# Graph transformer layer with two graph convolutions, linear attention and expert mixing

A Trainium2 kernel in raw Bass, and a series of changes to it. Each change is traced through the code, then its result is given.

The kernel handles 6250 nodes in 49 windows of 128 rows, first normalising all tiles and building degrees and attention sums, then running two graph-convolution layers. In each window the tensor engine adds 32 static message matmuls and a variable rest into `acc` in PSUM bank 0, starting from an identity matmul on `hself`, and the vector engine reads the sum out with scale and bias. Attention and a feed-forward mixer fill the gaps of the first layer; gating and eight experts fill those of the second. The sync engine streams tiles between DRAM and fixed SBUF buffers such as `u1`, `u2` and `hself`. The engines are ordered by named semaphores, and in the window loops the awaited counts grow with the window index.

## The inputs

The reference program's inputs, by name, type and shape:

~~~text
x: float32 [6250, 256]
src: int32 [200000]
dst: int32 [200000]
edge_weight: float32 [200000]
L0_gnn_ln6_g: float32 [256]
L0_gnn_ln6_b: float32 [256]
L0_gnn_W6: float32 [256, 256]
L0_gnn_b6: float32 [256]
L0_gnn_ln7_g: float32 [256]
L0_gnn_ln7_b: float32 [256]
L0_gnn_W7: float32 [256, 256]
L0_gnn_b7: float32 [256]
L0_gnn_Wp: float32 [256, 256]
L0_gnn_bp: float32 [256]
L0_mix_Wq: float32 [256, 256]
L0_mix_Wk: float32 [256, 256]
L0_mix_Wv: float32 [256, 256]
L0_mix_Wm: float32 [256, 256]
L0_mix_W1: float32 [512, 512]
L0_mix_W2: float32 [512, 256]
L0_mix_g1: float32 [256]
L0_mix_b1: float32 [256]
L0_mix_g2: float32 [256]
L0_mix_b2: float32 [256]
L0_ffn_Wg: float32 [256, 8]
L0_ffn_bg: float32 [8]
L0_ffn_W1: float32 [8, 256, 512]
L0_ffn_b1: float32 [8, 512]
L0_ffn_W2: float32 [8, 512, 256]
L0_ffn_b2: float32 [8, 256]
~~~

## The kernel

This version passes the check below. Parts that the changes do not touch are left out, as marked.

~~~python
from contextlib import ExitStack
import numpy as np
import concourse.bass as bass
from concourse import mybir
ALU = mybir.AluOpType
ACT = mybir.ActivationFunctionType
AX = mybir.AxisListType
F32 = mybir.dt.float32
I32 = mybir.dt.int32
BF16 = mybir.dt.bfloat16
F16 = mybir.dt.float16
P = 128
N_NODES, N_EDGES, D = 6250, 200000, 256
KB = D // P
W = -(-N_NODES // P)
NCH = -(-N_EDGES // P)
U = 4
PIECES = 8
STATIC = U * PIECES
SLOTS = 16
EARLY = 2, 1
RU = 2
NCOL = -(-(NCH + STATIC + 2 * U) // 8) * 8
RB = -(-NCH // P)
REST_FROM = NCOL
HEADS, HD = 8, 32
HPB = P // HD
NE, HID = 8, 512
HBLK = HID // P
EW_COLS = NE * (KB * HID + HBLK * D)
EW_STEP = -(-EW_COLS // W // 8) * 8
Z_UP, W_UP, H_UP = 1024.0, 1024.0, 256.0
HALVES = ((0, 0), (0, 1), (1, 0))
EPS = 1e-5
ATT_EPS = 1e-6
Q, QN = 4, P // 4
PARTS = 3
XG = 7
H_ACT = 4 * XG
RSQRT_BITS = 0x5F3759DF
NEWTON = 3
LN_LINKS = 5 + 3 * NEWTON
WEIGHT_LOADS = 20
N_CONSTS = 16
assert W % 2 == 1 and W % XG == 0 and Q * W <= 256
class Chain:
    def __init__(self, eng, sem, per, turn):
        self.eng, self.sem, self.per, self.turn, self.n = eng, sem, per, turn, 0
    def link(self, ins):
        self.n += 1
        ins.then_inc(self.sem, 1)
        self.eng.wait_ge(self.sem, self.turn * self.per + self.n)
def gps_kernel(nc, x, src_cols, dst_cols, ew_cols, dst_rows, vecs, W6T, W7T, WpT, Wq, Wk, Wv, Wm, W1, W2,
               ln_cols, mix_cols, Wg, bg, eW, eb1, eb2, out):
    with ExitStack() as ctx:
        def sb(name, shape, dt=F32):
            return ctx.enter_context(nc.sbuf_tensor(name, shape, dt))
        sems = {}
        class Sems:
            def __getitem__(self, name):
                if name not in sems:
                    sems[name] = ctx.enter_context(nc.semaphore(name))
                return sems[name]
        s = Sems()
        dve_, act_, pe_, pool_, sp_ = nc.vector, nc.scalar, nc.tensor, nc.gpsimd, nc.sync
        xn_d = nc.dram_tensor("xn_d", [(W + 1) * P, D], F32).ap()
        h1_d = nc.dram_tensor("h1_d", [(W + 2) * P, D], F32).ap()
        h2_d = nc.dram_tensor("h2_d", [(W + 2) * P, D], F32).ap()
        x1_d = nc.dram_tensor("x1_d", [(W + 1) * P, D], F32).ap()
        r_d = nc.dram_tensor("r_d", [(W + 1) * P, D], F32).ap()
        def rows(table, block):
            return table[bass.ds(block * P, P), :]
# ... lines 73 to 129 left out
        bank = [ctx.enter_context(nc.psum_tensor(f"bank{i}", [P, 512], F32)) for i in range(8)]
        def half(b, n=P):
            return bank[b][:, 0:KB * n].rearrange("p (k n) -> p k n", k=KB)
        acc = bank[0][:, 0:D]
        def wide(b):
            return bank[b][:, 0:D]
        def col(ap, shape):
            return ap.to_broadcast(shape)
# ... lines 138 to 147 left out
            def __init__(self, flat, at, end):
                self.flat, self.at, self.end = flat, at, end
            def take(self, n, dt=F32):
                words = n if dt == F32 else -(-n // 2)
                piece = self.flat[:, self.at:self.at + words]
                self.at += words
                assert self.at <= self.end
                return piece if dt == F32 else piece.bitcast(dt)
# ... lines 156 to 172 left out
        def first_column(eng, w):
            return eng.value_load(tab[0:1, 0, bass.ds(w, 1)], min_val=0, max_val=NCH)
        def end_column(eng, layer, w):
            end = eng.value_load(tab[0:1, 1, bass.ds(w, 1)], min_val=STATIC + 1, max_val=NCOL - RU + 1)
            off = eng.value_load(tab[0:1, 2 + layer, bass.ds(w, 1)], min_val=0, max_val=(2 * W + 1) * NCOL)
            return end, off
        def rest_table(eng, layer, w):
            n = eng.value_load(tab[0:1, 4, bass.ds(w, 1)], min_val=RU, max_val=NCOL)
            base = eng.value_load(tab[0:1, 5 + layer, bass.ds(w, 1)], min_val=0, max_val=2 * W * NCOL)
            return n, base
        @block.sync
        def _(sp):
# ... lines 185 to 194 left out
            for i in range(5):
                sp.dma_start(vec[:, i, :], vecs[i:i + 1, :].to_broadcast([P, D])).then_inc(s["weights_in"], 16)
                n += 1
            with nc.allow_non_contiguous_dma(reason="a few columns"):
# ... lines 199 to 206 left out
            sp.wait_ge(s["consts"], N_CONSTS)
            for table, b in ((xn_d, W), (h1_d, 0), (h1_d, W + 1), (h2_d, W + 1), (x1_d, W), (r_d, 0)):
                sp.dma_start(rows(table, b), zero_tile[:, :]).then_inc(s["blank_out"], 16)
            def tile(t, b):
                r0 = sp.snap(t * P) if not isinstance(t, int) else t * P
                sp.wait_ge(s["xn_done"], t + 1)
                sp.dma_start(xn_d[bass.ds(r0, P), :], t_b[b][:, :]).then_inc(s[f"xn_out{b}"], 16)
            tile(0, 0)
            with sp.Fori(0, (W - 1) // 2) as p:
# ... lines 216 to 218 left out
            for q in range(Q):
                sp.dma_start(dis[q * QN:(q + 1) * QN, 1:W + 1], dis_q[:, q, :]).then_inc(s["dis_in"], 16)
            for n in range(W // XG):
                mine = n % 2 == 0
                g = n // 2 if mine else H_ACT // XG + n // 2
                sp.wait_ge(s["h_dve" if mine else "h_act"], (n // 2 + 1) * XG)
                sp.dma_start(h1_d[(g * XG + 1) * P:((g + 1) * XG + 1) * P, :].rearrange("(t p) d -> p t d", p=P),
                             xh[:, g * XG:(g + 1) * XG, :]).then_inc(s["h1_out"], 16)
            sp.wait_ge(s["blank_out"], 16 * 6)
# ... lines 228 to 230 left out
                sp.wait_ge(s[f"xn_out{b}"], 16 * ((W + 1 - b) // 2))
            sp.sem_inc(s["table1"], 1)
            sp.dma_start(hself[:, :], rows(h1_d, 1)).then_inc(s["self_in"], 16)
            sp.dma_start(u1[:, :], rows(xn_d, 0)).then_inc(s["xn_in"], 16)
            with sp.Fori(0, W) as w:
                here, after, after2 = sp.snap(w * P), sp.snap((w + 1) * P), sp.snap((w + 2) * P)
                piece = sp.snap(w * EW_STEP)
                sp.wait_ge(s["ew_low"], w)
                sp.dma_start(ew_in[:, :], eW[:, bass.ds(piece, EW_STEP)]).then_inc(s["experts_in"], 16)
                sp.wait_ge(s["self_used"], w + 1)
                sp.dma_start(hself[:, :], h1_d[bass.ds(after2, P), :]).then_inc(s["self_in"], 16)
                sp.wait_ge(s["r_done"], w)
                sp.dma_start(u2[:, :], x[bass.ds(here, P), :]).then_inc(s["x_again"], 16)
                sp.wait_ge(s["xn1_tp"], w + 1)
                sp.wait_ge(s["xn_kept"], w + 1)
                sp.dma_start(u1[:, :], xn_d[bass.ds(after, P), :]).then_inc(s["xn_in"], 16)
                sp.wait_ge(s["h2_done"], w + 1)
                sp.dma_start(h2_d[bass.ds(here, P), :], u4[:, :]).then_inc(s["h2_out"], 16)
                sp.wait_ge(s["x1_done"], w + 1)
                sp.dma_start(x1_d[bass.ds(here, P), :], u5[:, :]).then_inc(s["x1_out"], 16)
                sp.wait_ge(s["r_done"], w + 1)
                sp.dma_start(r_d[bass.ds(after, P), :], u6[:, :]).then_inc(s["r_out"], 16)
            sp.wait_ge(s["h2_done"], W + 1)
            sp.dma_start(rows(h2_d, W), u4[:, :]).then_inc(s["h2_out"], 16)
            sp.wait_ge(s["h2_out"], 16 * (W + 1))
            sp.wait_ge(s["x1_out"], 16 * W)
            sp.wait_ge(s["r_out"], 16 * W)
            sp.wait_ge(s["self_in"], 16 * (W + 1))
            sp.wait_ge(s["xn_in"], 16 * (W + 1))
            sp.sem_inc(s["table2"], 1)
            sp.dma_start(hself[:, :], rows(h2_d, 1)).then_inc(s["self2_in"], 16)
            sp.dma_start(u1[:, :], rows(x1_d, 0)).then_inc(s["x1_in"], 16)
            def out_tile(w):
                sp.wait_ge(s["facc"], (NE + 1) * (w + 1))
                sp.dma_start(rows(out, w), u8[:, :]).then_inc(s["out_stored"], 16)
            def r_tile(w):
                sp.wait_ge(s["x3_done"], w)
                sp.dma_start(u2[:, :], rows(r_d, w)).then_inc(s["r_in"], 16)
            with sp.Fori(0, W) as w:
                here, nxt, nxt2 = sp.snap(w * P), sp.snap((w + 1) * P), sp.snap((w + 2) * P)
                sp.wait_ge(s["x3_done"], w)
                sp.dma_start(u2[:, :], r_d[bass.ds(here, P), :]).then_inc(s["r_in"], 16)
                sp.wait_ge(s["self2_used"], w + 1)
                sp.dma_start(hself[:, :], h2_d[bass.ds(nxt2, P), :]).then_inc(s["self2_in"], 16)
                sp.wait_ge(s["x2_done"], w + 2)
                sp.dma_start(u1[:, :], x1_d[bass.ds(nxt, P), :]).then_inc(s["x1_in"], 16)
                sp.wait_ge(s["facc"], (NE + 1) * (w + 1))
                sp.dma_start(out[bass.ds(here, P), :], u8[:, :]).then_inc(s["out_stored"], 16)
            r_tile(W)
            out_tile(W)
            out_tile(W + 1)
            sp.wait_ge(s["out_stored"], 16 * (W + 2))
# ... lines 283 to 285 left out
        def _(pool):
            c = s["consts"]
            n = 0
            def const(ins):
                nonlocal n
                n += 1
                ins.then_inc(c, 1)
            const(pool.memset(ident[:, :], 0.0))
            const(pool.memset(ones_row[:, :], 1.0))
            const(pool.memset(zero_tile[:, :], 0.0))
            const(pool.memset(headmask[:, :], 1.0))
            const(pool.memset(valid[:, :], 1.0))
            const(pool.memset(lowtri[:, :, :], 1.0))
            const(pool.iota(iota_p[:, :], [[1, P]], channel_multiplier=0, allow_small_or_imprecise_dtypes=True))
            const(pool.iota(iota_q[:, :], [[1, Q * W]], channel_multiplier=0, allow_small_or_imprecise_dtypes=True))
            const(pool.memset(win_first[:, W:W + 1], 0.0))
            const(pool.iota(win_first[:, 0:W], [[P, W]], channel_multiplier=0, allow_small_or_imprecise_dtypes=True))
            const(pool.iota(chunk_id[:, :], [[P, RB]], channel_multiplier=1, allow_small_or_imprecise_dtypes=True))
            pool.wait_ge(c, n)
            const(pool.affine_select(out=ident[:, :], in_=ident[:, :], compare_op=ALU.not_equal, fill=1.0, base=0,
# ... lines 306 to 350 left out
        def _(act):
            act.wait_ge(s["consts"], N_CONSTS)
            def xn_tile(t, b, p):
                act.wait_ge(s[f"xn_out{b}"], 16 * p)
                act.wait_ge(s["xn_tp"], t)
                act.activation(t_b[b][:, :], xh[:, bass.ds(t, 1), :], ACT.Identity, scale=rstd_all[:, bass.ds(t, 1)],
                               bias=shift_all[:, bass.ds(t, 1)]).then_inc(s["xn_done"], 1)
            def turned(t):
                act.wait_ge(s["xn_tp"], t + 1)
                act.wait_ge(s["h_ps"], t)
                act.copy(xT[:, :, :], half(1)).then_inc(s["xT_set"], 1)
# ... lines 362 to 383 left out
            with act.Fori(H_ACT, W) as t:
                act.activation(xh[:, bass.ds(t, 1), :], xh[:, bass.ds(t, 1), :], ACT.Copy,
                               scale=dis[:, bass.ds(t + 1, 1)]).then_inc(s["h_act"], 1)
            def next_h(w):
                act.wait_ge(s["z1_tp"], w + 1)
                act.wait_ge(s["h7_ps"], w)
                act.copy(zT[:, :, :], half(1)).then_inc(s["z1T_set"], 1)
            def next_h_scaled(w):
                act.wait_ge(s["h7_ps"], w + 1)
                act.wait_ge(s["h2_out"], 16 * w)
                act.activation(u4[:, :], wide(7), ACT.Copy, scale=dis[:, bass.ds(w, 1)]).then_inc(s["h2_done"], 1)
            with act.Fori(0, W) as w:
                act.wait_ge(s["xn1_tp"], w + 1)
                act.wait_ge(s["hh_ps"], w)
                act.copy(xT[:, :, :], half(5)).then_inc(s["xn1T_set"], 1)
                act.wait_ge(s["q_min"], w + 1)
                act.activation(t_a[1][:, :], t_a[0][:, :], ACT.Exp).then_inc(s["q_exp"], 1)
                act.wait_ge(s["x1_done"], w)
                act.copy(xn_keep[:, :], u1[:, :]).then_inc(s["xn_kept"], 1)
                act.wait_ge(s["experts_in"], 16 * (w + 1))
                act.activation(ew_part[0][:, bass.ds(w * EW_STEP, EW_STEP)], ew_in[:, :], ACT.Copy,
# ... lines 405 to 410 left out
                act.wait_ge(s["mn_tp"], w + 1)
                act.copy(nT[:, :, :], half(5)).then_inc(s["mnT_set"], 1)
                act.wait_ge(s["hh_ps"], w + 1)
                act.wait_ge(s["y1_ps"], w)
# ... lines 415 to 420 left out
            act.wait_ge(s["y1_ps"], W)
            def window2(w, epilogue=True):
                act.wait_ge(s["zn_set"], w)
                act.wait_ge(s["hid_ps"], NE * w)
# ... lines 425 to 450 left out
        def inv_sqrt(dve, ch, v, minus_half, y, t):
            dve.tensor_scalar(minus_half, v, -0.5, None, ALU.mult)
            ch.link(dve.tensor_scalar(y.bitcast(I32), v.bitcast(I32), 1, None, ALU.arith_shift_right))
            ch.link(dve.tensor_scalar(y.bitcast(I32), y.bitcast(I32), -1.0, float(RSQRT_BITS), ALU.mult, ALU.add))
            for _ in range(NEWTON):
                ch.link(dve.tensor_tensor(t, y, y, ALU.mult))
                ch.link(dve.tensor_tensor(t, t, minus_half, ALU.mult))
                ch.link(dve.scalar_tensor_tensor(out=y, in0=t, scalar=1.5, in1=y, op0=ALU.add, op1=ALU.mult))
        def layer_norm(dve, ch, *tiles):
            n = len(tiles)
            for i, (xin, _) in enumerate(tiles):
                last = dve.bn_stats(st[:, 6 * i:6 * i + 6], xin)
            ch.link(last)
            dve.sem_inc(s["dve_gate"], 1)
            for i in range(n):
                last = dve.bn_aggr(mv[:, 2 * i:2 * i + 2], st[:, 6 * i:6 * i + 6])
            ch.link(last)
            var, minus_half, rs, tmp = (rstd[:, i * n:(i + 1) * n] for i in range(4))
            ch.link(dve.tensor_scalar(var, mv[:, 0:2 * n].rearrange("p (i a) -> p i a", a=2)[:, :, 1], EPS, None, ALU.add))
            inv_sqrt(dve, ch, var, minus_half, rs, tmp)
            return [dve.tensor_scalar(xout, xin, mv[:, 2 * i:2 * i + 1], rs[:, i:i + 1], ALU.subtract, ALU.mult)
                    for i, (xin, xout) in enumerate(tiles)]
        @block.vector
        def _(dve):
# ... lines 475 to 553 left out
            def stat(i):
                return st_all[:, :, i]
# ... lines 556 to 572 left out
            dve.wait_ge(s["tab_set"], 7)
            def degrees(t, b, lo, next_first=False):
                mine = iota_qb[:, bass.ds(t * Q, Q)]
                if not isinstance(t, int):
# ... lines 577 to 604 left out
            def degrees_read(t):
                dve.wait_ge(s["deg_ps"], t + 1)
                dve.tensor_reduce(deg_q[:, bass.ds(t * Q, Q)],
                                  bank[0][0:QN, 0:PARTS * Q].rearrange("p (a q) -> p q a", a=PARTS), AX.X,
                                  ALU.add).then_inc(s["deg_read"], 1)
            def keys_low(t):
                dve.wait_ge(s["k_ps"], t + 1)
                dve.wait_ge(s["k_exp"], t)
                dve.tensor_scalar(u2[:, :], wide(3), 0.0, None, ALU.min).then_inc(s["k_min"], 1)
# ... lines 614 to 647 left out
            with dve.Fori(0, H_ACT) as t:
                row = xh[:, bass.ds(t, 1), :].rearrange("p a b -> p (a b)")
                dve.tensor_scalar(row, row, dis[:, bass.ds(t + 1, 1)], None, ALU.mult).then_inc(s["h_dve"], 1)
            dve.wait_ge(s["kv_acc"], W)
            for k in range(KB):
# ... lines 653 to 658 left out
            def scatter_group(v, k, first):
                dve.wait_ge(s["main_used"], v + k * U + U)
                slot = k * U % SLOTS
                dve.tensor_copy(idx_s[:, slot:slot + U], src_row[:, bass.ds(first + k * U, U)]).then_inc(s["idx_set"], U)
                for j in range(U):
                    c = first + (k * U + j)
                    m = dve.tensor_scalar(ss[:, slot + j, :], iw[:, :], dst_f[:, bass.ds(c, 1)],
                                          ew[:, bass.ds(c, 1)], ALU.is_equal, ALU.mult)
                m.then_inc(s["main_set"], U)
            def scatter_rest(lo, end, off):
                with dve.Fori(lo + STATIC, end, RU) as col0:
                    dve.wait_ge(s["rest_used"], col0 + off + RU)
                    dve.tensor_copy(idx_r[:, :], src_row[:, bass.ds(col0, RU)]).then_inc(s["idx_rest_set"], RU)
                    for j in range(RU):
                        m = dve.tensor_scalar(sr[:, j, :], iw_rest[:, :], dst_f[:, bass.ds(col0 + j, 1)],
                                              ew[:, bass.ds(col0 + j, 1)], ALU.is_equal, ALU.mult)
                    m.then_inc(s["rest_set"], RU)
            def set_window(layer, w, node_w):
                dve.tensor_scalar(iw[:, :], iota_p[:, :], win_first[:, bass.ds(node_w, 1)], None,
                                  ALU.add).then_inc(s["iw_set"], 1)
                dve.wait_ge(s["iw_set"], layer * W + w + 1)
            def set_rest(layer, w):
                dve.tensor_scalar(iw_rest[:, :], iota_p[:, :], win_first[:, bass.ds(w, 1)], None,
                                  ALU.add).then_inc(s["iw_rest_set"], 1)
                dve.wait_ge(s["iw_rest_set"], layer * W + w + 1)
# ... lines 684 to 688 left out
            def window1(w, last=False):
# ... lines 690 to 692 left out
                for k in range(PIECES):
                    if k == 3:
                        end, off = end_column(dve, 0, w)
                        first, v_next = first_column(dve, w + 1), (w + 1) * STATIC
                    if k == 5:
                        dve.wait_ge(s["main_set"], v + STATIC)
                        set_window(0, w + 1, w + 1)
                        scatter_group(v_next, 0, first)
                        set_rest(0, w)
                        scatter_rest(lo, end, off)
                    if k == 6:
                        scatter_group(v_next, 1, first)
                    if k == 1:
                        dve.wait_ge(s["q_ps"], w + 1)
                        dve.tensor_scalar(t_a[0][:, :], wide(2), 0.0, None, ALU.min).then_inc(s["q_min"], 1)
                        dve.wait_ge(s["q_exp"], w + 1)
                        dve.wait_ge(s["nd_ps"], w)
                        dve.scalar_tensor_tensor(out=t_b[0][:, :], in0=wide(2), scalar=0.0, in1=t_a[1][:, :],
                                                 op0=ALU.max, op1=ALU.add).then_inc(s["q_done"], 1)
                    if k == 2:
                        dve.wait_ge(s["nd_ps"], w + 1)
                        nd = half(3, P + HPB)
                        tc.link(dve.tensor_scalar(zden[:, :, :], nd[:, :, P:P + HPB], ATT_EPS, None, ALU.add))
                        tc.link(dve.reciprocal(zrec[:, :, :], zden[:, :, :]))
                        dve.wait_ge(s["msg_tp"], w)
                        for kb in range(KB):
                            m = dve.tensor_tensor(
                                u8[:, kb * P:(kb + 1) * P].rearrange("p (h d) -> p h d", h=HPB),
                                nd[:, kb, 0:P].rearrange("p (h d) -> p h d", h=HPB),
                                zrec[:, kb, :].unsqueeze(2).to_broadcast([P, HPB, HD]), ALU.mult)
                        m.then_inc(s["msg_done"], 1)
                    if k == 4:
                        dve.wait_ge(s["m_ps"], w + 1)
                        layer_norm(dve, tc, (wide(4), u7[:, :]))[0].then_inc(s["mn_done"], 1)
                    if k == 6:
                        dve.wait_ge(s["x_again"], 16 * (w + 1))
                        dve.wait_ge(s["xn_kept"], w + 1)
                        tc.link(dve.tensor_tensor(t_c[0][:, :], xn_keep[:, :], u2[:, :], ALU.add))
                        tc.link(dve.tensor_tensor(t_c[0][:, :], t_c[0][:, :], vec[:, 5, :], ALU.add))
                    if k == 5:
                        piece = bass.ds(w * EW_STEP, EW_STEP)
                        dve.wait_ge(s["ew_high"], w + 1)
                        dve.scalar_tensor_tensor(out=ew_part[1][:, piece], in0=ew_in[:, :], scalar=W_UP,
                                                 in1=ew_part[0][:, piece], op0=ALU.mult,
                                                 op1=ALU.subtract).then_inc(s["ew_low"], 1)
                    if k + 5 < PIECES:
                        scatter_group(v, k + 5, lo)
                scatter_group(v_next, 2, first)
                dve.wait_ge(s["rest_used"], end + off + RU)
                dve.scalar_tensor_tensor(out=t_b[1][:, :], in0=acc, scalar=dis[:, bass.ds(w + 1, 1)], in1=vec[:, 0, :],
                                         op0=ALU.mult, op1=ALU.add).then_inc(s["acc_read"], 1)
                scatter_group(v_next, 3, first)
                dve.wait_ge(s["acc_read"], w + 1)
                dve.wait_ge(s["x1_out"], 16 * w)
                dve.scalar_tensor_tensor(out=u5[:, :], in0=t_b[1][:, :], scalar=0.0, in1=xn_keep[:, :], op0=ALU.max,
                                         op1=ALU.add).then_inc(s["x1_done"], 1)
                dve.wait_ge(s["x1_done"], w + 1)
                dve.wait_ge(s["z1_tp"], w + 1)
                dve.wait_ge(s["y1_ps"], w + 1)
# ... lines 752 to 754 left out
                if not last:
                    scatter_group(v_next, 4, first)
                tc.link(dve.tensor_tensor(t_c[1][:, :], t_c[1][:, :], vec[:, 3, :], ALU.mult))
                dve.wait_ge(s["r_out"], 16 * w)
                dve.tensor_tensor(u6[:, :], t_c[1][:, :], t_c[0][:, :], ALU.add).then_inc(s["r_done"], 1)
                assert tc.n == tc.per, tc.n
            with dve.Fori(0, W - 1) as w:
                window1(w)
            window1(W - 1, last=True)
            dve.wait_ge(s["x1_out"], 16 * W)
            dve.wait_ge(s["r_out"], 16 * W)
# ... lines 766 to 773 left out
            def add_expert(w, e):
                dve.wait_ge(s["y_ps"], NE * w + e + 1 + 2)
                dve.wait_ge(s["facc"], (NE + 1) * w + 1 + e)
                dve.scalar_tensor_tensor(out=u8[:, :], in0=wide((7, 5)[e % 2]), scalar=mask_c[:, e:e + 1], in1=u8[:, :],
                                         op0=ALU.mult, op1=ALU.add).then_inc(s["facc"], 1)
            def hidden_low(w, e):
                dve.wait_ge(s["h_high"], NE * w + e + 1)
                dve.scalar_tensor_tensor(out=hT_part[e % 2][1][:, :, :], in0=hT[e % 2][:, :, :], scalar=H_UP,
                                         in1=hT_part[e % 2][0][:, :, :], op0=ALU.mult,
                                         op1=ALU.subtract).then_inc(s["h_low"], 1)
            def window2(w, msgs=True, epilogue=True):
                dve.wait_ge(s["zc_high"], w + 1)
                dve.scalar_tensor_tensor(out=nT_part[1][:, :, :], in0=zT[:, :, :], scalar=Z_UP, in1=nT_part[0][:, :, :],
                                         op0=ALU.mult, op1=ALU.subtract).then_inc(s["zc_set"], 1)
                if msgs:
                    lo = first_column(dve, w)
                    v = (W + w) * STATIC
# ... lines 791 to 796 left out
                for k in range(PIECES):
                    if k:
                        hidden_low(w, k - 1)
                    if msgs and k == 6:
                        set_rest(1, w)
                        scatter_rest(lo, end, off)
                    if k > 1:
                        add_expert(w, k - 2)
                    if msgs and k + 4 < PIECES:
                        scatter_group(v, k + 4, lo)
                    if msgs and k == 3:
                        end, off = end_column(dve, 1, w)
                        first, v_next = first_column(dve, w + 1), (W + w + 1) * STATIC
                    if msgs and k == 5:
                        dve.wait_ge(s["main_set"], v + STATIC)
                        set_window(1, w + 1, w + 1)
                        scatter_group(v_next, 0, first)
                    if msgs and k == 6:
                        scatter_group(v_next, 1, first)
                    if msgs and k == 7:
                        scatter_group(v_next, 2, first)
                    if epilogue and k == 1:
                        dve.wait_ge(s["p_ps"], w + 1)
                        dve.wait_ge(s["r_in"], 16 * (w + 1))
# ... lines 821 to 823 left out
                        layer_norm(dve, tc, (u4[:, :], u5[:, :]))[0].then_inc(s["z3_done"], 1)
                    if epilogue and k == 4:
                        dve.wait_ge(s["g_ps"], w + 1)
                        tc.link(dve.tensor_tensor(lg[:, :], bank[3][:, 0:NE], bgr[:, :], ALU.add))
# ... lines 828 to 834 left out
                        dve.tensor_scalar(mask_n[:, :], rank[:, :], 2.0, None, ALU.is_lt).then_inc(s["mask_done"], 1)
                    if epilogue and k == 6:
                        dve.wait_ge(s["b2_ps"], w + 1)
                        dve.wait_ge(s["facc"], (NE + 1) * w + 1)
                        dve.tensor_tensor(u6[:, :], wide(4), u4[:, :], ALU.add).then_inc(s["x3b_done"], 1)
                if epilogue:
                    assert tc.n == tc.per, tc.n
                hidden_low(w, NE - 1)
                add_expert(w, NE - 2)
                if msgs:
                    dve.wait_ge(s["rest_used"], end + off + RU)
                    dve.scalar_tensor_tensor(out=u7[:, :], in0=acc, scalar=dis[:, bass.ds(w + 1, 1)], in1=vec[:, 1, :],
                                             op0=ALU.mult, op1=ALU.add).then_inc(s["acc2_read"], 1)
                    scatter_group(v_next, 3, first)
                    dve.wait_ge(s["acc2_read"], w + 1)
                    dve.wait_ge(s["x1_in"], 16 * (w + 1))
                    dve.wait_ge(s["x2_tp"], w + 1)
                    dve.scalar_tensor_tensor(out=u3[:, :], in0=u7[:, :], scalar=0.0, in1=u1[:, :], op0=ALU.max,
                                             op1=ALU.add).then_inc(s["x2_done"], 1)
                add_expert(w, NE - 1)
            with dve.Fori(0, W) as w:
                window2(w)
            window2(W, msgs=False)
            window2(W + 1, msgs=False, epilogue=False)
        @block.tensor
        def _(pe):
            pe.sem_inc(s["main_used"], SLOTS)
            pe.sem_inc(s["rest_used"], REST_FROM + RU)
            pe.sem_inc(s["rest_set"], REST_FROM)
# ... lines 864 to 866 left out
            pe.wait_ge(s["weights_in"], 16 * WEIGHT_LOADS)
            def mm(out_ap, lhsT, rhs, first, last, **kw):
                return pe.matmul(out_ap, lhsT, rhs, start=first, stop=last, **kw)
            for i, wt in enumerate((w6, w7)):
                for k in range(KB):
                    m = mm(bank[1 + i][0:1, 0:D], lncol[:, 2 * i + 1, k:k + 1], wt[:, k, :], k == 0, k == KB - 1)
                m.then_inc(s["shift_ps"], 1)
            for j in range(HBLK):
                for k in range(KB):
                    m = mm(bank[3][:, j:j + 1], w1[:, KB + k, j * P:(j + 1) * P], mixcol[:, 1, k:k + 1], k == 0,
                           k == KB - 1)
            m.then_inc(s["shift_ps"], 1)
            for k in range(KB):
                mm(bank[5 + k][:, 0:P + 1], zero_tile[:, 0:P], zero_tile[:, 0:P + 1], True, True)
            pe.wait_ge(s["weights_set"], 1)
            mm(wide(2), ones_row[:, :], hb[:, 0, :], True, True).then_inc(s["hb_ps"], 1)
            def flip(b, src, done):
                for k in range(KB):
                    m = pe.transpose(half(b)[:, k, :], src[:, k * P:(k + 1) * P], ident[:, :])
                m.then_inc(done, 1)
            def by_rows(b, xt, wt, done, bias=None):
                if bias is not None:
                    mm(wide(b), ones_row[:, :], bias, True, False)
                for k in range(KB):
                    m = mm(wide(b), xt[:, k, :], wt[:, k, :], bias is None and k == 0, k == KB - 1)
                m.then_inc(done, 1)
            def turn(t, b):
                pe.wait_ge(s["xn_done"], t + 1)
                pe.wait_ge(s["xT_set"], t)
                flip(1, t_b[b], s["xn_tp"])
            def degrees(t, b):
                pe.wait_ge(s["deg_set"], t + 1)
                pe.wait_ge(s["deg_read"], t)
                for c in range(STATIC):
                    mm(bank[0][0:QN, 0:PARTS * Q], oh_node[b][:, c, :], oh_w[b][:, c, :, :].rearrange("p a q -> p (a q)"),
                       c == 0, True, skip_group_check=True)
            def degrees_rest(n, base):
                with pe.Fori(0, n, RU) as i:
                    pe.wait_ge(s["deg_rest_set"], base + i + RU)
                    for c in range(RU):
                        m = mm(bank[0][0:QN, 0:PARTS * Q], ohr_node[:, c, :],
                               ohr_w[:, c, :, :].rearrange("p a q -> p (a q)"), False, True, skip_group_check=True)
                    m.then_inc(s["deg_rest_used"], RU)
                mm(bank[2][0:1, 0:1], zero_tile[:, 0:1], zero_tile[:, 0:1], True, True).then_inc(s["deg_ps"], 1)
            def tile(t, following=True):
                pe.wait_ge(s["xT_set"], t + 1)
                pe.wait_ge(s["k_done"], t)
                by_rows(3, xT, wk, s["k_ps"])
                pe.wait_ge(s["v_set"], t)
                by_rows(4, xT, wv, s["v_ps"])
                ranges = rest_table(pe, 0, t + 1) if following else None
                pe.wait_ge(s["h_set"], t)
                by_rows(7, xT, w6, s["h_ps"])
                return ranges
            def kv(t):
                pe.wait_ge(s["k_done"], t + 1)
                pe.wait_ge(s["v_set"], t + 1)
                for k in range(KB):
                    m = mm(bank[5 + k][:, 0:P + 1], u1[:, k * P:(k + 1) * P], vx[:, k, :], False, True,
                           skip_group_check=True)
                m.then_inc(s["kv_acc"], 1)
            pe.wait_ge(s["tab_set"], 7)
            turn(0, 0)
            degrees(0, 0)
            degrees_rest(*rest_table(pe, 0, 0))
            with pe.Fori(0, (W - 1) // 2) as p:
                for b in (1, 0):
                    t = 2 * p + (1 - b)
                    ranges = tile(t)
                    turn(t + 1, b)
                    degrees(t + 1, b)
                    degrees_rest(*ranges)
                    kv(t)
            tile(W - 1, following=False)
            kv(W - 1)
            def messages(turn, v, k):
                pe.wait_ge(s["main_set"], v + k * U + U)
                for n in range(k * U, k * U + U):
                    pe.wait_ge(s[f"main_in{n % SLOTS}"], 16 * (turn * (STATIC // SLOTS) + n // SLOTS + 1))
                    mm(acc, ss[:, n % SLOTS, :], gs[:, n % SLOTS, :], False, True,
                       skip_group_check=True).then_inc(s["main_used"], 1)
            def rest_messages(n, base):
                with pe.Fori(0, n, RU) as i:
                    pe.wait_ge(s["rest_set"], base + i + (REST_FROM + RU))
                    for j in range(RU):
                        pe.wait_ge(s[f"rest_in{j}"], (base + i) * (16 // RU) + 16)
                        mm(acc, sr[:, j, :], gr[:, j, :], False, True, skip_group_check=True).then_inc(s["rest_used"], 1)
            pe.wait_ge(s["kvx_set"], 1)
            pe.wait_ge(s["tab_set"], 7)
            def next_h_turn(w):
                pe.wait_ge(s["z1_done"], w + 1)
                pe.wait_ge(s["z1T_set"], w)
                flip(1, u3, s["z1_tp"])
            def next_h(w):
                pe.wait_ge(s["z1T_set"], w + 1)
                pe.wait_ge(s["h2_done"], w)
                by_rows(7, zT, w7, s["h7_ps"], bias=hb[:, 1, :])
            with pe.Fori(0, W) as w:
                v = w * STATIC
                pe.wait_ge(s["acc_read"], w)
                pe.wait_ge(s["self_in"], 16 * (w + 1))
                mm(acc, ident[:, :], hself[:, :], True, True).then_inc(s["self_used"], 1)
                for k in range(PIECES):
                    messages(w, v, k)
                    if k == 0:
                        pe.wait_ge(s["xn_in"], 16 * (w + 1))
                        pe.wait_ge(s["mnT_set"], w)
                        flip(5, u1, s["xn1_tp"])
                    if k == 1:
                        pe.wait_ge(s["xn1T_set"], w + 1)
                        pe.wait_ge(s["q_done"], w)
                        for j in range(KB):
                            for i in range(KB):
                                m = mm(half(2)[:, j, :], wq[:, i, j * P:(j + 1) * P], xT[:, i, :], i == 0, i == KB - 1)
                        m.then_inc(s["q_ps"], 1)
                    if k == 2:
                        pe.wait_ge(s["q_done"], w + 1)
                        pe.wait_ge(s["msg_done"], w)
                        for j in range(KB):
                            m = mm(half(3, P + HPB)[:, j, :], t_b[0][:, j * P:(j + 1) * P], kvx[:, j, :], True, True)
                        m.then_inc(s["nd_ps"], 1)
                        next_h_turn(w)
                    if k == 3:
                        pe.wait_ge(s["msg_done"], w + 1)
                        flip(5, u8, s["msg_tp"])
                        next_h(w)
                    if k == 4:
# ... lines 994 to 996 left out
                    if k == 5:
                        pe.wait_ge(s["mn_done"], w + 1)
                        flip(5, u7, s["mn_tp"])
                    if k == 6:
                        pe.wait_ge(s["mnT_set"], w + 1)
                        pe.wait_ge(s["hr_done"], HBLK * w)
                        for j in range(HBLK):
                            for i in range(2 * KB):
                                m = mm(bank[6][:, j * P:(j + 1) * P], w1[:, i, j * P:(j + 1) * P],
                                       (xT if i < KB else nT)[:, i % KB, :], i == 0, i == 2 * KB - 1)
                        m.then_inc(s["hh_ps"], 1)
                        n_rest, base = rest_table(pe, 0, w)
                    if k == 7:
                        pe.wait_ge(s["hr_done"], HBLK * (w + 1))
                        for i in range(HBLK):
                            m = mm(wide(4), hT[0][:, i, :], w2[:, i, :], i == 0, i == HBLK - 1)
                        m.then_inc(s["y1_ps"], 1)
                rest_messages(n_rest, base)
            next_h_turn(W)
            next_h(W)
            pe.sem_inc(s["y_ps"], 2)
            pe.wait_ge(s["ew_low"], W)
            pe.wait_ge(s["h2_done"], W + 1)
            def hidden(w, e):
                pe.wait_ge(s["zc_set"], w + 1)
                pe.wait_ge(s["gelu_done"], HBLK * (NE * w + max(e - 1, 0)))
                for j in range(HBLK):
                    for i in range(KB):
                        for a, b in HALVES:
                            m = mm(bank[(6, 2)[e % 2]][:, j * P:(j + 1) * P], ew1[a][:, e, i, j * P:(j + 1) * P],
                                   nT_part[b][:, i, :], i == 0 and (a, b) == HALVES[0],
                                   i == KB - 1 and (a, b) == HALVES[-1])
                m.then_inc(s["hid_ps"], 1)
            def expert_out(w, e):
                pe.wait_ge(s["h_low"], NE * w + e + 1)
                pe.wait_ge(s["facc"], (NE + 1) * w + (e if e >= 2 else 0))
                for i in range(HBLK):
                    for b, a in HALVES:
                        m = mm(wide((7, 5)[e % 2]), hT_part[e % 2][b][:, i, :], ew2[a][:, e, i, :],
                               i == 0 and (b, a) == HALVES[0], i == HBLK - 1 and (b, a) == HALVES[-1])
                m.then_inc(s["y_ps"], 1)
            def window2(w, msgs=True, epilogue=True):
                if msgs:
                    v = (W + w) * STATIC
                    pe.wait_ge(s["acc2_read"], w)
                    pe.wait_ge(s["self2_in"], 16 * (w + 1))
                    mm(acc, ident[:, :], hself[:, :], True, True).then_inc(s["self2_used"], 1)
                for k in range(PIECES):
                    if msgs:
                        messages(W + w, v, k)
                    if epilogue and k == 0:
                        pe.wait_ge(s["x2_done"], w + 1)
                        pe.wait_ge(s["zn_set"], w)
                        flip(1, u3, s["x2_tp"])
                    if epilogue and k == 1:
                        pe.wait_ge(s["x2T_set"], w + 1)
                        pe.wait_ge(s["x3b_done"], w)
                        by_rows(4, xT, wp, s["p_ps"])
                    if epilogue and k == 3:
                        pe.wait_ge(s["z3_done"], w + 1)
                        flip(1, u5, s["z3_tp"])
                    if epilogue and k == 4:
                        pe.wait_ge(s["zn_set"], w + 1)
                        pe.wait_ge(s["maskT_set"], w)
                        for i in range(KB):
                            m = mm(bank[3][:, 0:NE], zT[:, i, :], wg[:, i, :], i == 0, i == KB - 1)
                        m.then_inc(s["g_ps"], 1)
                    if epilogue and k == 5:
                        pe.wait_ge(s["mask_done"], w + 1)
                        pe.transpose(bank[3][0:NE, P // 2:P // 2 + P], mask_n[:, :], ident[:, :]).then_inc(s["mt_ps"], 1)
                    if epilogue and k == 6:
                        pe.wait_ge(s["maskT_set"], w + 1)
                        pe.wait_ge(s["x3_done"], w + 1)
                        mm(wide(4), maskT[:, :], eb2r[:, :], True, True).then_inc(s["b2_ps"], 1)
                    hidden(w, k)
                    if msgs and k == 7:
                        rest_messages(n_rest, base)
                    if k:
                        expert_out(w, k - 1)
                    if msgs and k == 6:
                        n_rest, base = rest_table(pe, 1, w)
                expert_out(w, NE - 1)
# ... lines 1079 to 1082 left out
def kernel(**inputs):
# ... lines 1084 to 1087 left out
    def columns(e, **kw):
        return np.ascontiguousarray(np.pad(e, (0, NCOL * P - N_EDGES), **kw).reshape(NCOL, P).T)
# ... lines 1090 to 1092 left out
    def col(v):
        return np.ascontiguousarray(v.reshape(-1, P).T)
# ... lines 1095 to 1112 left out
    args = [nc.dram_tensor(f"in_{n}", v.shape, mybir.dt.from_np(v.dtype), kind="ExternalInput").ap()
            for n, v in arrays.items()]
    out = nc.dram_tensor("out", ((W + 2) * P, D), F32, kind="ExternalOutput").ap()
# ... lines 1116 to 1119 left out
~~~

## The check

Each version is built for the chip and then run in the instruction-level simulator with its race detector on. The run must end, and the outputs must be finite and agree with the reference within bounds. A version can fail by a data race (a PSUM bank conflict among them), a semaphore race, a deadlock, NaN or inf, wrong values, a read of memory that it has not written, or a refusal by the build. The simulator fills memory that was never written with NaN and refuses most reads of bytes that still belong to an earlier tile.

## Change 1, to the kernel above

~~~diff
--- before.py
+++ after.py
@@ -237,8 +237,6 @@
                 piece = sp.snap(w * EW_STEP)
                 sp.wait_ge(s["ew_low"], w)
                 sp.dma_start(ew_in[:, :], eW[:, bass.ds(piece, EW_STEP)]).then_inc(s["experts_in"], 16)
-                sp.wait_ge(s["self_used"], w + 1)
-                sp.dma_start(hself[:, :], h1_d[bass.ds(after2, P), :]).then_inc(s["self_in"], 16)
                 sp.wait_ge(s["r_done"], w)
                 sp.dma_start(u2[:, :], x[bass.ds(here, P), :]).then_inc(s["x_again"], 16)
                 sp.wait_ge(s["xn1_tp"], w + 1)
@@ -246,6 +244,8 @@
                 sp.dma_start(u1[:, :], xn_d[bass.ds(after, P), :]).then_inc(s["xn_in"], 16)
                 sp.wait_ge(s["h2_done"], w + 1)
                 sp.dma_start(h2_d[bass.ds(here, P), :], u4[:, :]).then_inc(s["h2_out"], 16)
+                sp.wait_ge(s["acc_read"], w + 1)
+                sp.dma_start(hself[:, :], h1_d[bass.ds(after2, P), :]).then_inc(s["self_in"], 16)
                 sp.wait_ge(s["x1_done"], w + 1)
                 sp.dma_start(x1_d[bass.ds(here, P), :], u5[:, :]).then_inc(s["x1_out"], 16)
                 sp.wait_ge(s["r_done"], w + 1)
@@ -270,7 +270,7 @@
                 here, nxt, nxt2 = sp.snap(w * P), sp.snap((w + 1) * P), sp.snap((w + 2) * P)
                 sp.wait_ge(s["x3_done"], w)
                 sp.dma_start(u2[:, :], r_d[bass.ds(here, P), :]).then_inc(s["r_in"], 16)
-                sp.wait_ge(s["self2_used"], w + 1)
+                sp.wait_ge(s["acc2_read"], w + 1)
                 sp.dma_start(hself[:, :], h2_d[bass.ds(nxt2, P), :]).then_inc(s["self2_in"], 16)
                 sp.wait_ge(s["x2_done"], w + 2)
                 sp.dma_start(u1[:, :], x1_d[bass.ds(nxt, P), :]).then_inc(s["x1_in"], 16)
@@ -721,6 +721,10 @@
                                 nd[:, kb, 0:P].rearrange("p (h d) -> p h d", h=HPB),
                                 zrec[:, kb, :].unsqueeze(2).to_broadcast([P, HPB, HD]), ALU.mult)
                         m.then_inc(s["msg_done"], 1)
+                    if k == 3:
+                        dve.wait_ge(s["self_in"], 16 * (w + 1))
+                        dve.scalar_tensor_tensor(out=hself[:, :], in0=hself[:, :], scalar=dis[:, bass.ds(w + 1, 1)],
+                                                 in1=vec[:, 0, :], op0=ALU.mult, op1=ALU.add).then_inc(s["self_done"], 1)
                     if k == 4:
                         dve.wait_ge(s["m_ps"], w + 1)
                         layer_norm(dve, tc, (wide(4), u7[:, :]))[0].then_inc(s["mn_done"], 1)
@@ -739,7 +743,8 @@
                         scatter_group(v, k + 5, lo)
                 scatter_group(v_next, 2, first)
                 dve.wait_ge(s["rest_used"], end + off + RU)
-                dve.scalar_tensor_tensor(out=t_b[1][:, :], in0=acc, scalar=dis[:, bass.ds(w + 1, 1)], in1=vec[:, 0, :],
+                dve.wait_ge(s["self_done"], w + 1)
+                dve.scalar_tensor_tensor(out=t_b[1][:, :], in0=acc, scalar=dis[:, bass.ds(w + 1, 1)], in1=hself[:, :],
                                          op0=ALU.mult, op1=ALU.add).then_inc(s["acc_read"], 1)
                 scatter_group(v_next, 3, first)
                 dve.wait_ge(s["acc_read"], w + 1)
@@ -807,6 +812,10 @@
                     if msgs and k == 3:
                         end, off = end_column(dve, 1, w)
                         first, v_next = first_column(dve, w + 1), (W + w + 1) * STATIC
+                    if msgs and k == 3:
+                        dve.wait_ge(s["self2_in"], 16 * (w + 1))
+                        dve.scalar_tensor_tensor(out=hself[:, :], in0=hself[:, :], scalar=dis[:, bass.ds(w + 1, 1)],
+                                                 in1=vec[:, 1, :], op0=ALU.mult, op1=ALU.add).then_inc(s["self2_done"], 1)
                     if msgs and k == 5:
                         dve.wait_ge(s["main_set"], v + STATIC)
                         set_window(1, w + 1, w + 1)
@@ -843,7 +852,8 @@
                 add_expert(w, NE - 2)
                 if msgs:
                     dve.wait_ge(s["rest_used"], end + off + RU)
-                    dve.scalar_tensor_tensor(out=u7[:, :], in0=acc, scalar=dis[:, bass.ds(w + 1, 1)], in1=vec[:, 1, :],
+                    dve.wait_ge(s["self2_done"], w + 1)
+                    dve.scalar_tensor_tensor(out=u7[:, :], in0=acc, scalar=dis[:, bass.ds(w + 1, 1)], in1=hself[:, :],
                                              op0=ALU.mult, op1=ALU.add).then_inc(s["acc2_read"], 1)
                     scatter_group(v_next, 3, first)
                     dve.wait_ge(s["acc2_read"], w + 1)
@@ -943,7 +953,7 @@
                 pe.wait_ge(s["main_set"], v + k * U + U)
                 for n in range(k * U, k * U + U):
                     pe.wait_ge(s[f"main_in{n % SLOTS}"], 16 * (turn * (STATIC // SLOTS) + n // SLOTS + 1))
-                    mm(acc, ss[:, n % SLOTS, :], gs[:, n % SLOTS, :], False, True,
+                    mm(acc, ss[:, n % SLOTS, :], gs[:, n % SLOTS, :], n == 0, True,
                        skip_group_check=True).then_inc(s["main_used"], 1)
             def rest_messages(n, base):
                 with pe.Fori(0, n, RU) as i:
~~~

The vector engine now scales `hself` in place, adds the bias and uses it as addend when reading `acc`; reloads wait on `acc_read` or `acc2_read`, and the first message matmul starts `acc` afresh. Two things are to be checked: whether the in-place write of `hself` follows the identity matmul's read and precedes the reload, and whether the self term enters each window's sum exactly once.

The identity matmul opens the tensor engine's window, and the `nd_ps` matmul follows at k == 2. The Trainium skill, "TensorE: Matmul & The Clock Gate", states that matmuls complete in program order, so `dve.wait_ge(s["nd_ps"], w + 1)` puts the k == 3 rewrite of `hself` after that read. In layer two, `p_ps` at w + 1 does the same at k == 1. The addend read waits for `self_done` or `self2_done` and raises `acc_read` or `acc2_read`, for which each reload waits. `x_again`, needed earlier in the window, is loaded before that wait, and the vector engine raises `acc_read` ahead of `x1_done`, the sync engine's next wait.

In `messages`, n runs from 0 to 31, and `n == 0` passes the start flag. That matmul overwrites all 256 columns of `acc`, discarding the identity product; the waits on `acc_read` and `acc2_read` at w put it after the previous window's read. `hself` holds dis * self + bias, and the read adds dis * `acc`. The self term enters once.

Verdict: it passes the check.

Result: the version passed the check.

## Change 2, on top of change 1

~~~diff
--- before.py
+++ after.py
@@ -237,6 +237,8 @@
                 piece = sp.snap(w * EW_STEP)
                 sp.wait_ge(s["ew_low"], w)
                 sp.dma_start(ew_in[:, :], eW[:, bass.ds(piece, EW_STEP)]).then_inc(s["experts_in"], 16)
+                sp.wait_ge(s["self_used"], w + 1)
+                sp.dma_start(hself[:, :], h1_d[bass.ds(after2, P), :]).then_inc(s["self_in"], 16)
                 sp.wait_ge(s["r_done"], w)
                 sp.dma_start(u2[:, :], x[bass.ds(here, P), :]).then_inc(s["x_again"], 16)
                 sp.wait_ge(s["xn1_tp"], w + 1)
@@ -244,8 +246,6 @@
                 sp.dma_start(u1[:, :], xn_d[bass.ds(after, P), :]).then_inc(s["xn_in"], 16)
                 sp.wait_ge(s["h2_done"], w + 1)
                 sp.dma_start(h2_d[bass.ds(here, P), :], u4[:, :]).then_inc(s["h2_out"], 16)
-                sp.wait_ge(s["acc_read"], w + 1)
-                sp.dma_start(hself[:, :], h1_d[bass.ds(after2, P), :]).then_inc(s["self_in"], 16)
                 sp.wait_ge(s["x1_done"], w + 1)
                 sp.dma_start(x1_d[bass.ds(here, P), :], u5[:, :]).then_inc(s["x1_out"], 16)
                 sp.wait_ge(s["r_done"], w + 1)
@@ -257,6 +257,7 @@
             sp.wait_ge(s["r_out"], 16 * W)
             sp.wait_ge(s["self_in"], 16 * (W + 1))
             sp.wait_ge(s["xn_in"], 16 * (W + 1))
+            sp.wait_ge(s["xn1_tp"], W + 1)
             sp.sem_inc(s["table2"], 1)
             sp.dma_start(hself[:, :], rows(h2_d, 1)).then_inc(s["self2_in"], 16)
             sp.dma_start(u1[:, :], rows(x1_d, 0)).then_inc(s["x1_in"], 16)
@@ -721,10 +722,6 @@
                                 nd[:, kb, 0:P].rearrange("p (h d) -> p h d", h=HPB),
                                 zrec[:, kb, :].unsqueeze(2).to_broadcast([P, HPB, HD]), ALU.mult)
                         m.then_inc(s["msg_done"], 1)
-                    if k == 3:
-                        dve.wait_ge(s["self_in"], 16 * (w + 1))
-                        dve.scalar_tensor_tensor(out=hself[:, :], in0=hself[:, :], scalar=dis[:, bass.ds(w + 1, 1)],
-                                                 in1=vec[:, 0, :], op0=ALU.mult, op1=ALU.add).then_inc(s["self_done"], 1)
                     if k == 4:
                         dve.wait_ge(s["m_ps"], w + 1)
                         layer_norm(dve, tc, (wide(4), u7[:, :]))[0].then_inc(s["mn_done"], 1)
@@ -743,8 +740,7 @@
                         scatter_group(v, k + 5, lo)
                 scatter_group(v_next, 2, first)
                 dve.wait_ge(s["rest_used"], end + off + RU)
-                dve.wait_ge(s["self_done"], w + 1)
-                dve.scalar_tensor_tensor(out=t_b[1][:, :], in0=acc, scalar=dis[:, bass.ds(w + 1, 1)], in1=hself[:, :],
+                dve.scalar_tensor_tensor(out=t_b[1][:, :], in0=acc, scalar=dis[:, bass.ds(w + 1, 1)], in1=vec[:, 0, :],
                                          op0=ALU.mult, op1=ALU.add).then_inc(s["acc_read"], 1)
                 scatter_group(v_next, 3, first)
                 dve.wait_ge(s["acc_read"], w + 1)
@@ -949,11 +945,11 @@
                     kv(t)
             tile(W - 1, following=False)
             kv(W - 1)
-            def messages(turn, v, k):
+            def messages(turn, v, k, fresh=False):
                 pe.wait_ge(s["main_set"], v + k * U + U)
                 for n in range(k * U, k * U + U):
                     pe.wait_ge(s[f"main_in{n % SLOTS}"], 16 * (turn * (STATIC // SLOTS) + n // SLOTS + 1))
-                    mm(acc, ss[:, n % SLOTS, :], gs[:, n % SLOTS, :], n == 0, True,
+                    mm(acc, ss[:, n % SLOTS, :], gs[:, n % SLOTS, :], fresh and n == 0, True,
                        skip_group_check=True).then_inc(s["main_used"], 1)
             def rest_messages(n, base):
                 with pe.Fori(0, n, RU) as i:
@@ -971,6 +967,8 @@
                 pe.wait_ge(s["z1T_set"], w + 1)
                 pe.wait_ge(s["h2_done"], w)
                 by_rows(7, zT, w7, s["h7_ps"], bias=hb[:, 1, :])
+            pe.wait_ge(s["xn_in"], 16)
+            flip(5, u1, s["xn1_tp"])
             with pe.Fori(0, W) as w:
                 v = w * STATIC
                 pe.wait_ge(s["acc_read"], w)
@@ -979,10 +977,6 @@
                 for k in range(PIECES):
                     messages(w, v, k)
                     if k == 0:
-                        pe.wait_ge(s["xn_in"], 16 * (w + 1))
-                        pe.wait_ge(s["mnT_set"], w)
-                        flip(5, u1, s["xn1_tp"])
-                    if k == 1:
                         pe.wait_ge(s["xn1T_set"], w + 1)
                         pe.wait_ge(s["q_done"], w)
                         for j in range(KB):
@@ -1017,6 +1011,9 @@
                         m.then_inc(s["hh_ps"], 1)
                         n_rest, base = rest_table(pe, 0, w)
                     if k == 7:
+                        pe.wait_ge(s["xn_in"], 16 * (w + 2))
+                        pe.wait_ge(s["mnT_set"], w + 1)
+                        flip(5, u1, s["xn1_tp"])
                         pe.wait_ge(s["hr_done"], HBLK * (w + 1))
                         for i in range(HBLK):
                             m = mm(wide(4), hT[0][:, i, :], w2[:, i, :], i == 0, i == HBLK - 1)
@@ -1049,11 +1046,9 @@
                 if msgs:
                     v = (W + w) * STATIC
                     pe.wait_ge(s["acc2_read"], w)
-                    pe.wait_ge(s["self2_in"], 16 * (w + 1))
-                    mm(acc, ident[:, :], hself[:, :], True, True).then_inc(s["self2_used"], 1)
                 for k in range(PIECES):
                     if msgs:
-                        messages(W + w, v, k)
+                        messages(W + w, v, k, fresh=True)
                     if epilogue and k == 0:
                         pe.wait_ge(s["x2_done"], w + 1)
                         pe.wait_ge(s["zn_set"], w)
~~~

The first layer returns to the identity matmul for its self term, the second drops that matmul and starts `acc` with its first message, and the `u1` transpose moves one window ahead. Two things are to be checked: whether the early `flip(5, u1, ...)` is ordered with the users of `u1` and bank 5, and whether the second layer's first write of `acc` follows its last first-layer read.

One flip precedes the loop and one stands at k == 7, so `xn1_tp` is w + 1 when window w opens and ends at 50. The k == 7 flip waits for `xn_in` at 16 * (w + 2), the load of pass w; that load waits for `xn1_tp` and `xn_kept` at w + 1, the two readers of tile w. The closing wait at W + 1 covers the extra flip before `u1` takes `x1_d`. In bank 5 the flip follows `mnT_set` at w + 1, the scalar engine's last copy, and the next window's `flip(5, u8, s["msg_tp"])` follows `xn1T_set`.

The second layer's first write of `acc` is message n == 0 with `fresh=True`, and the tensor engine waits for `h2_done` at W + 1 before it. `next_h_scaled(W)` raises that count using column W of `dis`, the column with which window W - 1 reads `acc`. Those nodes' second-layer features come from that window's `u5`, which is built from `t_b[1]`, the output of the `acc` read. The write follows the read; later windows wait for `acc2_read`.

Verdict: it passes the check.

Result: the version passed the check.

## Change 3, on top of change 1

~~~diff
--- before.py
+++ after.py
@@ -237,6 +237,8 @@
                 piece = sp.snap(w * EW_STEP)
                 sp.wait_ge(s["ew_low"], w)
                 sp.dma_start(ew_in[:, :], eW[:, bass.ds(piece, EW_STEP)]).then_inc(s["experts_in"], 16)
+                sp.wait_ge(s["acc_read"], w + 1)
+                sp.dma_start(hself[:, :], h1_d[bass.ds(after2, P), :]).then_inc(s["self_in"], 16)
                 sp.wait_ge(s["r_done"], w)
                 sp.dma_start(u2[:, :], x[bass.ds(here, P), :]).then_inc(s["x_again"], 16)
                 sp.wait_ge(s["xn1_tp"], w + 1)
@@ -244,8 +246,6 @@
                 sp.dma_start(u1[:, :], xn_d[bass.ds(after, P), :]).then_inc(s["xn_in"], 16)
                 sp.wait_ge(s["h2_done"], w + 1)
                 sp.dma_start(h2_d[bass.ds(here, P), :], u4[:, :]).then_inc(s["h2_out"], 16)
-                sp.wait_ge(s["acc_read"], w + 1)
-                sp.dma_start(hself[:, :], h1_d[bass.ds(after2, P), :]).then_inc(s["self_in"], 16)
                 sp.wait_ge(s["x1_done"], w + 1)
                 sp.dma_start(x1_d[bass.ds(here, P), :], u5[:, :]).then_inc(s["x1_out"], 16)
                 sp.wait_ge(s["r_done"], w + 1)
@@ -974,8 +974,6 @@
             with pe.Fori(0, W) as w:
                 v = w * STATIC
                 pe.wait_ge(s["acc_read"], w)
-                pe.wait_ge(s["self_in"], 16 * (w + 1))
-                mm(acc, ident[:, :], hself[:, :], True, True).then_inc(s["self_used"], 1)
                 for k in range(PIECES):
                     messages(w, v, k)
                     if k == 0:
@@ -1049,8 +1047,6 @@
                 if msgs:
                     v = (W + w) * STATIC
                     pe.wait_ge(s["acc2_read"], w)
-                    pe.wait_ge(s["self2_in"], 16 * (w + 1))
-                    mm(acc, ident[:, :], hself[:, :], True, True).then_inc(s["self2_used"], 1)
                 for k in range(PIECES):
                     if msgs:
                         messages(W + w, v, k)
~~~

The identity matmuls on `hself` are removed from both layers, and the first layer's `hself` reload, with its wait on `acc_read`, moves ahead of the `x_again` load. Two things are to be checked: whether `window1` can reach `acc_read` at `w + 1` without any load the sync engine issues after that wait, and whether the first message matmul alone starts `acc` correctly in each window.

In pass w = 0 the sync engine passes `ew_low` at 0, issues the `experts_in` load and reaches `sp.wait_ge(s["acc_read"], w + 1)`, which needs 1. Behind it in the same pass stands `sp.dma_start(u2[:, :], x[bass.ds(here, P), :])`, the load that raises `x_again`. In `window1` the vector engine raises `acc_read` only after its loop over `PIECES`, yet at k == 6 of that loop it executes `dve.wait_ge(s["x_again"], 16 * (w + 1))`, which needs 16.

The start of `acc` is in order: `messages` passes `n == 0` as start flag, the first of 32 matmuls overwrites the region, and `pe.wait_ge(s["acc_read"], w)` puts it after the previous read.

The first place closes a circle in window 0. `x_again` is 0 because its load stands behind the sync engine's wait for `acc_read`. `acc_read` is 0 because its increment stands behind the vector engine's wait for `x_again`. The tensor engine can finish window 0 but then needs `acc_read` at 1 for window 1. No engine can break this.

Verdict: it deadlocks.

Result: the version deadlocked.

~~~text
DeadlockException: Deadlock detected!
simulate(): machine quiescent with 5 timeline(s) still parked — deadlock:
  Core 0: DVE waits for SP, SP waits for DVE.
  The program has branches, so an instruction said to be still to come may never run.
  Core 0: DVE is stuck at I-2759 (EventSemaphore, just before kernel.py:734): x_again (Sem122) is 0 and must be >= 16. SP I-180 (DMACopy, kernel.py:243) would add 16, but comes 3 instructions after I-6028, where SP is stuck.
  Core 0: SP is stuck at I-6028 (FusedRegOps, just before kernel.py:241): acc_read (Sem120) is 0 and must be >= 1. DVE I-2816 (TensorScalarPtr, kernel.py:747) would add 1, but comes 18 instructions after I-2759, where DVE is stuck; 1 more instruction would add to it.
[cut]
~~~

## Change 4, on top of change 2

~~~diff
--- before.py
+++ after.py
@@ -703,7 +703,7 @@
                         scatter_rest(lo, end, off)
                     if k == 6:
                         scatter_group(v_next, 1, first)
-                    if k == 1:
+                    if k == 0:
                         dve.wait_ge(s["q_ps"], w + 1)
                         dve.tensor_scalar(t_a[0][:, :], wide(2), 0.0, None, ALU.min).then_inc(s["q_min"], 1)
                         dve.wait_ge(s["q_exp"], w + 1)
@@ -949,7 +949,7 @@
                 pe.wait_ge(s["main_set"], v + k * U + U)
                 for n in range(k * U, k * U + U):
                     pe.wait_ge(s[f"main_in{n % SLOTS}"], 16 * (turn * (STATIC // SLOTS) + n // SLOTS + 1))
-                    mm(acc, ss[:, n % SLOTS, :], gs[:, n % SLOTS, :], fresh and n == 0, True,
+                    mm(acc, ss[:, n % SLOTS, :], gs[:, n % SLOTS, :], False, True,
                        skip_group_check=True).then_inc(s["main_used"], 1)
             def rest_messages(n, base):
                 with pe.Fori(0, n, RU) as i:
~~~

The vector engine's query step in `window1` moves from piece 1 to piece 0, and the message matmuls in `messages` always pass `False` as their start flag. Two things are to be checked: whether `q_ps` can reach `w + 1` with only the work issued before piece 0, and whether `acc` begins every window of both layers without the previous window's sum.

At k == 0 of window w the tensor engine runs `messages(w, v, 0)` and then the query matmuls that raise `q_ps`. The four messages need `main_set` at v + 4, and group 0 is set before the window opens, since `scatter_group(v, k + 5, lo)` starts at group 5. The query needs `xn1T_set` at w + 1, whose flip ran one window ahead, and `q_done` at w. So `q_ps` reaches w + 1 without later work from the vector engine.

In the first layer `mm(acc, ident[:, :], hself[:, :], True, True)` opens each window and resets `acc`. In the second layer, in the version it starts from, the only start flag on `acc` was `fresh and n == 0`; now all 32 messages pass `False`. The rest messages already passed `False`, and the other matmuls of `window2` write banks 1 to 7.

The Trainium skill, "PSUM — Partial Sum Buffer", states that a matmul without the flag adds where the written-bit is set and that only TensorE instructions change the bits. Window 0 therefore adds onto the first layer's last sum, and each later window onto all earlier ones, so `u7` is wrong.

Verdict: it gives wrong values.

Result: the version gave wrong values.

~~~text
output 0 (6250, 256): relative error 2.246e+00 (under 2e-2 is asked for); farthest at (6193, 153): -47.626556396484375 for 2.3903443813323975
~~~
